# A change to a kernel

A Trainium2 kernel in raw Bass. Each change is traced through the code before it is run; then its result is given, and at the end why.

## The inputs

The reference program's inputs, by name, type and shape:

~~~text
L0_attn_x: float32 [8, 256, 128]
L0_attn_ln_g: float32 [128]
L0_attn_ln_b: float32 [128]
L0_attn_w1_w: float32 [128, 128]
L0_attn_w1_b: float32 [128]
L0_attn_v1_w: float32 [128, 128]
L0_attn_v1_b: float32 [128]
L0_attn_w2_w: float32 [128, 128]
L0_attn_w2_b: float32 [128]
L0_attn_conv_w: float32 [128, 1, 3]
L0_attn_A_log: float32 [128, 16]
L0_attn_D_skip: float32 [128]
L0_attn_W_dt: float32 [128, 128]
L0_attn_b_dt: float32 [128]
L0_attn_W_B: float32 [128, 16]
L0_attn_W_C: float32 [128, 16]
L0_ffn_Wqkv: float32 [6, 128, 3072]
L0_ffn_q_scale: float32 [6, 64]
L0_ffn_k_scale: float32 [6, 64]
L0_ffn_Wo: float32 [6, 1024, 128]
L0_ffn_ln_g: float32 [6, 128]
L0_ffn_ln_b: float32 [6, 128]
L0_ffn_W1: float32 [6, 128, 682]
L0_ffn_b1: float32 [6, 682]
L0_ffn_W2: float32 [6, 341, 128]
L0_ffn_b2: float32 [6, 128]
~~~

## The kernel

This version passes the check below. Parts that the changes do not touch are left out, as marked.

~~~python
from contextlib import ExitStack
import numpy as np
import concourse.bass as bass
from concourse import mybir
F32 = mybir.dt.float32
BF16 = mybir.dt.bfloat16
F32R = mybir.dt.float32r
ALU = mybir.AluOpType
ACT = mybir.ActivationFunctionType
AX = mybir.AxisListType
P = 128
BATCH, SEQ = 8, 256
HEADS, DH = 16, 64
PAIRS = HEADS // 2
WIN = 32
NWIN = SEQ // WIN
CHUNK_SEQS = 2
COLS = CHUNK_SEQS * SEQ
CHUNKS = BATCH // CHUNK_SEQS
TOKENS = BATCH * SEQ
DEPTH = 6
INNER = HEADS * DH
HIDDEN = int(P * 4 * 2 / 3)
HIDDEN_CUTS = [(a, min(P, HIDDEN - a)) for a in range(0, HIDDEN, P)]
STATES = 16
QK_SCALE = 8.0
EPS = 1e-5
SUBSTEPS = PAIRS
RING = 12
SCORES_LAG = SUBSTEPS + 2
EXP_LAG = SCORES_LAG + 1
TURN_LAG = SCORES_LAG + 2
VALUES_LAG = SCORES_LAG + 3
V_LAG = 5
PROBS = 3
# ... lines 36 to 41 stand in the diff
C_MASK = C_STAY
C_SPREAD = C_MASK + NWIN * 2 * WIN
C_END = C_SPREAD + GROUPS * P
V_QS, V_KS, V_G, V_B, V_B2, V_BA, V_BG, V_END = 0, 1, 2, 3, 4, 5, 8, 11
M_G, M_B, M_W1B, M_V1B, M_W2B, M_D, M_BDT, M_CONV, M_ALOG, M_END = 0, 1, 2, 3, 4, 5, 6, 7, 10, 26
def norm_row(p, which):
    return 32 * (2 * (p % 2) + which) + 2 * (p // 2)
class Waits:
    def __init__(self, engine):
        self.engine, self.passed = engine, {}
    def wait_ge(self, sem, value):
        if value > self.passed.get(sem, 0):
            self.passed[sem] = value
            self.engine.wait_ge(sem, value)
ITEMS = DEPTH * CHUNKS
# ... lines 57 to 60 left out
class Step:
    def __init__(self, t):
# ... lines 63 to 71 left out
        self.norms = self.item(t, 8)
# ... lines 73 to 79 left out
        self.out_first = next(((self.item(t, at), i) for i, at in ((0, 14), (1, 16)) if self.item(t, at) is not None), None)
# ... lines 81 to 83 left out
        self.root = self.item(t, 24)
        self.hidden = next(((self.item(t, 25 + j), j) for j in range(len(HIDDEN_CUTS)) if self.item(t, 25 + j) is not None), None)
# ... lines 86 to 92 left out
        self.enter = (n + 1, p - 2) if n + 1 < CHUNKS and p in (2, 3, 4) else None
# ... lines 94 to 111 left out
class Banks:
    def __init__(self):
        self.of, self.uses = {}, []
        for c in range(CHUNKS):
            self.use(("turn", c), "x_kept", c + 1)
        for k in range(STACKS):
            self.stack(k)
            if k == 0:
                self.scan()
# ... lines 121 to 123 left out
        self.of[key] = len(self.uses)
# ... lines 125 to 130 left out
    def norm(self, key):
        self.use(("center", key), "ln_kept", LN_ORDER[key] + 1)
    def var(self, key):
        self.use(("var", key), "ln_var_kept", LN_ORDER[key] + 1)
    def stack(self, k):
        self.norm(("enter", k, 0))
        self.var(("enter", k, 0))
        for st in PLAN:
# ... lines 139 to 145 left out
            if st.var is not None:
                self.var(("ffn", k, st.var))
            if st.center is not None:
                self.norm(("ffn", k, st.center))
            if st.out_last is not None:
# ... lines 151 to 155 left out
            if st.ffn_out is not None:
                self.use(("ffn_out", k, st.ffn_out), "ffn_added", g + st.ffn_out + 1)
            if st.enter and st.enter[1] == 0:
                self.norm(("enter", k, st.enter[0]))
            if st.enter and st.enter[1] == 1:
                self.var(("enter", k, st.enter[0]))
# ... lines 162 to 164 left out
    def scan(self):
# ... lines 166 to 174 left out
    def side(self, what):
        if what is None:
# ... lines 177 to 181 left out
        elif i in (0, 3):
            self.norm(("scan", c, i // 3))
        elif i in (1, 4):
            self.var(("scan", c, i // 3))
# ... lines 186 to 189 left out
        elif i == 9:
            self.use(("m_dt", c), "m_z", c + 1)
            self.use(("m_bc", c), "m_bc_lo", c + 1)
LN_ORDER = {}
for _k in range(STACKS):
    for _key in [("enter", _k, c) for c in range(CHUNKS)] + [("ffn", _k, n) for n in range(ITEMS)]:
        LN_ORDER[_key] = len(LN_ORDER)
    if _k == 0:
        for _key in [("scan", c, i) for c in range(CHUNKS) for i in range(2)]:
            LN_ORDER[_key] = len(LN_ORDER)
LN_AFFINE = {}
for _key in LN_ORDER:
    if _key[0] == "ffn" or (_key[0] == "scan" and _key[2] == 1):
# ... lines 203 to 212 stand in the diff
half_added end_pe end_dve end_act end_pool
m_loaded m_a m_zeroed m_sel m_x1 m_v1 m_dt m_bc m_padded m_gate m_conv0 m_conv1 m_conv m_u m_z m_neg m_exp m_bc_hi m_bc_lo
m_corr m_ln m_corr1 m_ln1 m_step m_drive_in m_b m_c m_acc m_decay m_drive m_scan m_c_kept m_hc
m_skip m_gated m_last m_done out_turned out_kept out_stored""".split()
def macaron_kernel(nc, x_in, consts_in, vec_in, mvec_in, wqkv_in, wo_in, w1_in, w2_in,
                   mw_in, wb_in, out):
    ctx = ExitStack()
    with ctx:
        def sb(name, shape, dt=F32):
            return ctx.enter_context(nc.sbuf_tensor(name, shape, dt))
        def bank(name):
            return ctx.enter_context(nc.psum_tensor(name, [P, COLS], F32))
        S = {name: ctx.enter_context(nc.semaphore(name)) for name in SEMS}
        consts = sb("consts", [P, C_STAY])
        ident = consts[:, C_IDENT:C_IDENT + P]
        center = consts[:, C_CENTER:C_CENTER + P]
        mean = consts[:, C_MEAN:C_MEAN + 1].broadcast_to([P, P])
        tables = consts[:, C_TABLES:C_TABLES + 4 * SEQ].rearrange("p (i t) -> p i t", i=4)
        mask_bf = sb("mask_bf", [P, NWIN * 2 * WIN], BF16)
        ident_bf = sb("ident_bf", [P, P], BF16)
        vec = sb("vec", [P, DEPTH * V_END])
        x = sb("x", [P, TOKENS])
        xs = sb("xs", [P, BATCH, SEQ])
        wqk_raw = sb("wqk_raw", [P, 3, 2 * P])
        wqk_hi = sb("wqk_hi", [P, PAIRS, 2 * P], F32R)
        wqk_lo = sb("wqk_lo", [P, PAIRS, 2 * P], F32R)
        xs_hi = sb("xs_hi", [P, 2, COLS], F32R)
        xs_lo = sb("xs_lo", [P, 2, COLS], F32R)
        spread_sel = sb("spread_sel", [P, GROUPS * P], F32R)
        wv = sb("wv", [P, 2, INNER])
        wo = sb("wo", [P, PAIRS, P])
        w1 = sb("w1", [P, 2 * HIDDEN])
        w2 = sb("w2", [P, len(HIDDEN_CUTS), P])
        qk_ring = [sb("q_ring", [P, RING, COLS]), sb("k_ring", [P, RING, COLS])]
        v_buf = sb("v_buf", [P, 2, 2 * NWIN, 4 * DH])
# ... lines 248 to 253 stand in the diff
        k_inv = sb("k_inv", [P, WIN + COLS])
        inv_hi, inv_lo = sb("inv_hi", [P, COLS], F32R), sb("inv_lo", [P, COLS], F32R)
        att = sb("att", [P, PAIRS, COLS])
        row_max = sb("row_max", [P, 2, NWIN])
        row_sum = sb("row_sum", [P, 2, NWIN])
        probs = sb("probs", [P, PROBS, COLS])
# ... lines 260 to 266 stand in the diff
        scores = bank("scores")
        attp = [bank("attp0"), bank("attp1")]
        sums = bank("sums")
        general = [bank("general0"), bank("general1")]
        SIDE = ("q", "k")
        recast = att[:, 0:5, :].rearrange("p a c -> p (a c)")
        stage_v = qk_ring[0][:, 0:4, :].rearrange("p r (h d) -> p (r h) d", d=P)
        stage_out = qk_ring[1][:, 0:4, :].rearrange("p r (h d) -> p (r h) d", d=P)
        first_raw = att[:, PAIRS // 2:, :].rearrange("p a (b c) -> p (a b) c", c=2 * P)
        out_tiles = out.rearrange("b (h p) d -> p (b h) d", p=P)
        tiles = [qk_ring[k][:, i, :] for k in (0, 1) for i in range(RING)]
        m_xn, m_z, m_e, m_ln, m_corr, m_y = tiles[0:6]
        m_u, m_dt, m_dtu, m_gate = tiles[6:8], tiles[8:10], tiles[10:12], tiles[12:14]
# ... lines 280 to 294 left out
        def chunk(c):
            return x[:, c * COLS:(c + 1) * COLS]
# ... lines 297 to 300 left out
        def both(a):
            return a.unsqueeze(1).broadcast_to([P, CHUNK_SEQS, SEQ])
# ... lines 303 to 306 left out
        def spread_keys(y):
            return y.unsqueeze(2).broadcast_to([P, NWIN, 2 * WIN])
# ... lines 309 to 313 left out
        for k in range(STACKS):
            count += 1
            SHIFTED["enter", k, 0] = count
            for st in PLAN:
                for key in (("att", k, st.out_last), ("ffn", k, st.ffn_out), ("enter", k, st.enter[0] if st.enter and st.enter[1] == 2 else None)):
                    if key[2] is not None:
                        count += 1
                        SHIFTED[key] = count
        def shifted_for(k, n):
            return SHIFTED["enter", k, n] if n < CHUNKS else SHIFTED["ffn", k, n - CHUNKS]
        def sync_program(e):
# ... lines 325 to 331 left out
            e.dma_start(mw, mw_in.rearrange("m d n -> d m n")).then_inc(S["m_loaded"], 16)
            e.dma_start(wbc, wb_in).then_inc(S["m_loaded"], 16)
            e.dma_start(mvec, mvec_in).then_inc(S["m_loaded"], 16)
# ... lines 335 to 340 left out
        def sync_stack(e, w, k):
            for c in range(CHUNKS):
# ... lines 343 to 346 left out
                e.dma_start(base_dram[:, c * COLS:(c + 1) * COLS], chunk(c)).then_inc(S[f"base{c}_stored"], 16)
            if k == 0:
                w.wait_ge(S["bf16_consts"], 1)
            src = wqkv_in[0].rearrange("d (k p c) -> d k p c", k=3, c=P)
            for j in range(2):
                e.dma_start(first_raw[:, :, j * P:(j + 1) * P], src[:, j, :, :]).then_inc(S["first_loaded"], 16)
# ... lines 353 to 356 left out
            for st in PLAN:
                if st.now:
                    move_partners(e, w, k, *st.now, 0)
                if st.out_last is not None and st.out_last % CHUNKS == CHUNKS - 1 and st.out_last // CHUNKS + 1 < DEPTH:
                    load_wo(e, w, k, st.out_last // CHUNKS + 1)
                if st.ffn_out is not None and st.ffn_out % CHUNKS == CHUNKS - 1 and st.ffn_out // CHUNKS + 1 < DEPTH:
# ... lines 363 to 365 left out
                if st.load:
                    layer, p = st.load
                    w.wait_ge(S["wqk_lo"], (k * DEPTH + layer) * PAIRS + p - 2 if p >= 3 else (k * DEPTH + layer) * PAIRS)
                    src = wqkv_in[layer].rearrange("d (k c) -> d k c", k=3)[:, 0:2, p * P:(p + 1) * P]
                    e.dma_start(raw_of(p).rearrange("d (k c) -> d k c", k=2), src).then_inc(S["raw_loaded"], 16)
# ... lines 371 to 374 left out
            for c in range(CHUNKS):
# ... lines 376 to 379 left out
                e.dma_start(qk_ring[0][:, c, :], base_dram[:, c * COLS:(c + 1) * COLS]).then_inc(S[f"base{c}_loaded"], 16)
        def move_partners(e, w, k, n, p, which):
# ... lines 382 to 384 left out
            for r in range(0, P, WIN):
                to = r + WIN if r % DH == 0 else r - WIN
                e.dma_start(partner[to:to + WIN, which, :], sines[r:r + WIN, which, :]).then_inc(S[f"moved_{side}"], 16)
# ... lines 388 to 398 left out
        def load_w2(e, w, k, layer):
            w.wait_ge(S["ffn_done"], k * ITEMS + layer * CHUNKS)
            full = len(HIDDEN_CUTS) - 1
            src = w2_in[layer][0:full * P, :].rearrange("(j d) n -> d j n", d=P)
            e.dma_start(w2[:, 0:full, :], src).then_inc(S["w2_loaded"], 16)
# ... lines 404 to 435 left out
        def pe_center(e, w, key, src):
            g = pe_bank(w, ("center", key))
            e.matmul(g[:, :], center, src, start=True, stop=True).then_inc(S["ln_centered"], 1)
        def pe_var(e, w, key):
            g = pe_bank(w, ("var", key))
            w.wait_ge(S["ln_squared"], LN_ORDER[key] + 1)
            e.matmul(g[:, :], mean, rstd[:, :], start=True, stop=True).then_inc(S["ln_var"], 1)
        def pe_enter(e, w, k, c, stage):
            if stage == 0:
# ... lines 445 to 448 left out
                pe_center(e, w, ("enter", k, c), chunk(c))
            elif stage == 1:
                pe_var(e, w, ("enter", k, c))
# ... lines 452 to 469 left out
        def pe_values(e, w, k, n, s, blocks):
# ... lines 471 to 474 left out
            for kb in blocks:
                width = 2 * WIN if kb < NWIN - 1 else WIN
                for h in range(4):
                    lhs = v_buf[32 * h:32 * h + 32, n % 2, seq * NWIN + kb, group * DH:(group + 1) * DH]
                    rhs = probs_t[32 * h:32 * h + 32, b, kb * 64 + WIN:kb * 64 + WIN + width]
                    o = attp[h // 2][DH * (h % 2):DH * (h % 2) + DH, kb * WIN:kb * WIN + width]
# ... lines 481 to 483 left out
        def pe_scores(e, w, k, n, s):
# ... lines 485 to 490 left out
            for win in range(NWIN):
                for h in range(4):
                    slot, r0 = slot_of(n, 2 * group + h // 2), DH * (h % 2)
                    t0, back = seq * SEQ + win * WIN, WIN if win else 0
                    qw = qk_ring[0][r0:r0 + DH, slot, t0:t0 + WIN]
                    kw = qk_ring[1][r0:r0 + DH, slot, t0 - back:t0 + WIN]
                    o = scores[32 * h:32 * h + 32, win * 2 * WIN + WIN - back:(win + 1) * 2 * WIN]
                    done = e.matmul(o, qw, kw, start=False, stop=True, skip_group_check=True)
            done.then_inc(S["scored"], 1)
        def pe_sums(e, w, k, n, couple):
            m = k * ITEMS + n
            if couple == 0:
                w.wait_ge(S["sums_kept"], m)
# ... lines 504 to 507 left out
            done.then_inc(S["squares_summed"], 1)
        def pe_spread(e, w, k, n, group):
            g = pe_bank(w, ("spread", k, n, group))
            sel = spread_sel[:, group * P:(group + 1) * P]
            w.wait_ge(S["inv_lo"], k * ITEMS + n + 1)
            e.matmul(g[:, :], sel, inv_lo[:, :], start=True, stop=False)
            e.matmul(g[:, :], sel, inv_hi[:, :], start=False, stop=True).then_inc(S["norm_spread"], 1)
        def pe_v(e, w, k, n, p):
# ... lines 516 to 519 left out
            for j in range(2):
                win = 2 * p + j
                lhs = xs[:, c * CHUNK_SEQS + win // NWIN, (win % NWIN) * WIN:(win % NWIN + 1) * WIN]
# ... lines 523 to 526 left out
        def pe_hidden(e, w, k, n, j):
# ... lines 528 to 530 left out
            w.wait_ge(S["ln_affine"], LN_AFFINE["ffn", k, n])
# ... lines 532 to 541 left out
        def tensor_stack(e, w, k):
            pe_enter(e, w, k, 0, 0)
            pe_enter(e, w, k, 0, 1)
            for st in PLAN:
# ... lines 546 to 555 left out
                if st.var is not None:
                    pe_var(e, w, ("ffn", k, st.var))
                if st.now:
                    pe_project(e, w, k, *st.now, 1)
                if st.values:
                    pe_values(e, w, k, *st.values, range(0, NWIN))
                if st.center is not None:
                    w.wait_ge(S["shifted"], SHIFTED["att", k, st.center])
                    pe_center(e, w, ("ffn", k, st.center), chunk_xs(st.center % CHUNKS))
                if st.out_last is not None:
                    pe_out(e, w, k, st.out_last, 2)
                if st.hidden:
                    pe_hidden(e, w, k, *st.hidden)
                if st.ffn_out is not None:
                    pe_ffn_out(e, w, k, st.ffn_out)
                if st.enter:
# ... lines 572 to 578 stand in the diff
            e.tensor_copy(mask_bf[:, :], recast[:, 0:C_SPREAD - C_MASK])
            e.tensor_copy(spread_sel[:, :], recast[:, C_SPREAD - C_MASK:C_END - C_STAY])
            w.wait_ge(S["consts_loaded"], 16)
            e.tensor_copy(ident_bf[:, :], ident).then_inc(S["bf16_consts"], 1)
            for c in range(CHUNKS):
                w.wait_ge(S["x_turned"], c + 1)
                e.tensor_copy(chunk(c), general_of(("turn", c))[:, :]).then_inc(S["x_kept"], 1)
            vector_stack(e, w, 0)
            e.drain().then_inc(S["end_dve"], 1)
            meet(w, 0)
            vector_scan(e, w)
            e.drain().then_inc(S["end_dve"], 1)
            meet(w, 1)
# ... lines 592 to 596 left out
        def dve_center(e, w, key):
            i = LN_ORDER[key]
            w.wait_ge(S["ln_centered"], i + 1)
            w.wait_ge(S["ln_scaled"], i)
            wait_xn_read(w, i)
            e.tensor_copy(centered[:, :], general_of(("center", key))[:, :]).then_inc(S["ln_kept"], 1)
        def wait_xn_read(w, i):
            before = next((key for key, at in LN_ORDER.items() if at == i - 1), None)
            if before and before[0] == "ffn":
                w.wait_ge(S["value_done"], (before[1] * ITEMS + before[2]) * 3 + 3)
            elif before and before in LN_AFFINE:
                w.wait_ge(S["ln_affine"], LN_AFFINE[before])
        def dve_var(e, w, key):
# ... lines 610 to 628 stand in the diff
            g, scale = by_seq(proj[which][:, :]), vcol(layer, V_QS + which)
            w.wait_ge(S["vec_loaded"], 16)
            w.wait_ge(S[f"squared_{side}"], i + 1)
            w.wait_ge(S[f"moved_{side}"], 64 * i)
            e.scalar_tensor_tensor(out=by_seq(sines[:, which, :]), in0=g, scalar=scale, in1=both(tables[:, 2 * which + 1, :]),
                                   op0=ALU.mult, op1=ALU.mult).then_inc(S[f"sin_{side}"], 1)
            held = n * PAIRS + p - RING
            if held >= 0:
                w.wait_ge(S["scored"], (k * ITEMS + held // PAIRS) * SUBSTEPS + 2 * (held % PAIRS // 2) + 2)
            e.scalar_tensor_tensor(out=by_seq(qk_ring[which][:, slot_of(n, p), :]), in0=g, scalar=scale,
                                   in1=both(tables[:, 2 * which, :]), op0=ALU.mult, op1=ALU.mult).then_inc(S[f"cos_{side}"], 1)
        def dve_split_pair(e, w, k, layer, p, raw):
            i = (k * DEPTH + layer) * PAIRS + p
            w.wait_ge(S["wqk_hi"], i + 1)
            e.tensor_tensor(wqk_lo[:, p, :], raw, wqk_hi[:, p, :].bitcast(F32), ALU.subtract).then_inc(S["wqk_lo"], 1)
        def dve_split_tokens(e, w, k, n):
            m = k * ITEMS + n
            src = chunk_xs(n % CHUNKS).rearrange("p s t -> p (s t)")
            w.wait_ge(S["xs_hi"], m + 1)
            e.tensor_tensor(xs_lo[:, n % 2, :], src, xs_hi[:, n % 2, :].bitcast(F32), ALU.subtract).then_inc(S["xs_lo"], 1)
        def dve_out(e, w, k, n, i):
            m, c = k * ITEMS + n, n % CHUNKS
            w.wait_ge(S["out_projected"], m * 3 + i + 1)
            w.wait_ge(S["shifted"], shifted_for(k, n))
            w.wait_ge(S["att_added"], m * 3 + i)
            e.tensor_tensor(chunk(c), chunk(c), general_of(("project", k, n, i))[:, :], ALU.add).then_inc(S["att_added"], 1)
        def dve_norms(e, w, k, n):
# ... lines 656 to 673 stand in the diff
            e.tensor_tensor(inv_lo[:, :], inv_norm[:, :], inv_hi[:, :].bitcast(F32), ALU.subtract).then_inc(S["inv_lo"], 1)
        def dve_k_inv(e, w, k, n, group):
            i = (k * ITEMS + n) * GROUPS + group
            w.wait_ge(S["norm_spread"], i + 1)
            w.wait_ge(S["k_norms_off"], 2 * i)
            e.tensor_copy(k_inv[:, WIN:], general_of(("spread", k, n, group))[:, :]).then_inc(S["k_inv_kept"], 1)
        def dve_scores(e, w, k, n, s):
            i, seq = (k * ITEMS + n) * SUBSTEPS + s, s % CHUNK_SEQS
            y = probs[:, i % PROBS, :]
            start = k_inv[:, seq * SEQ:seq * SEQ + 1]
            keys = bass.AP(start.tensor, start.offset, [list(start.ap[0]), [WIN, NWIN], [1, 2 * WIN]])
            w.wait_ge(S["scored"], i + 1)
            w.wait_ge(S["probs_turned"], i - PROBS + 1)
# ... lines 687 to 703 left out
        def dve_sum_inv(e, w, k, n, s):
            i, b = (k * ITEMS + n) * SUBSTEPS + s, s % 2
            w.wait_ge(S["row_sum"], i + 1)
            e.reciprocal(row_sum[:, b, :], row_sum[:, b, :]).then_inc(S["row_inv"], 1)
# ... lines 708 to 720 left out
        def dve_ffn_add(e, w, k, n):
            w.wait_ge(S["ffn_done"], k * ITEMS + n + 1)
            w.wait_ge(S["shifted"], SHIFTED["att", k, n])
            e.scalar_tensor_tensor(out=chunk(n % CHUNKS), in0=general_of(("ffn_out", k, n))[:, :], scalar=vcol(n // CHUNKS, V_B2),
                                   in1=chunk(n % CHUNKS), op0=ALU.add, op1=ALU.add).then_inc(S["ffn_added"], 1)
        def vector_stack(e, w, k):
            for stage in range(3):
                dve_enter(e, w, k, 0, stage)
            for p in range(2):
                dve_split_pair(e, w, k, 0, p, first_raw[:, p, :])
            dve_split_tokens(e, w, k, 0)
            for st in PLAN:
                if st.spread:
# ... lines 734 to 741 stand in the diff
                    dve_rotate(e, w, k, *st.now, 0)
                if st.scores:
                    dve_scores(e, w, k, *st.scores)
                if st.turn:
                    dve_turn(e, w, k, *st.turn)
                if st.scores:
                    dve_max(e, w, k, *st.scores)
                if st.exps:
                    dve_sums(e, w, k, *st.exps)
                if st.norms_back is not None:
                    dve_norms_low(e, w, k, st.norms_back)
                if st.scores:
                    dve_sub(e, w, k, *st.scores)
                if st.split is not None:
                    dve_split_tokens(e, w, k, st.split)
                if st.center is not None:
                    dve_center(e, w, ("ffn", k, st.center))
# ... lines 759 to 762 left out
                if st.out_last is not None:
# ... lines 764 to 766 left out
                if st.var is not None:
                    dve_var(e, w, ("ffn", k, st.var))
# ... lines 769 to 773 left out
                if st.ffn_out is not None:
                    dve_ffn_add(e, w, k, st.ffn_out)
                if st.first_split is not None:
                    dve_split_pair(e, w, k, 0, st.first_split, first_raw[:, st.first_split, :])
                if st.enter:
                    dve_enter(e, w, k, *st.enter)
            for c in range(CHUNKS):
                w.wait_ge(S[f"base{c}_loaded"], 16 * (k + 1))
                w.wait_ge(S["shifted"], SHIFTED["ffn", k, ITEMS - CHUNKS + c])
                e.scalar_tensor_tensor(out=chunk(c), in0=chunk(c), scalar=0.5, in1=qk_ring[0][:, c, :], op0=ALU.mult, op1=ALU.add)\
                    .then_inc(S["half_added"], 1)
        def scalar_program(e):
            w = Waits(e)
            scalar_stack(e, w, 0)
            e.drain().then_inc(S["end_act"], 1)
            meet(w, 0)
            scalar_scan(e, w)
# ... lines 791 to 799 stand in the diff
            e.activation(dst[0:64, :, :], src[0:64, :, :], ACT.Copy)
            e.activation(dst[64:P, :, 1:SEQ], src[64:P, :, 0:SEQ - 1], ACT.Copy).then_inc(S["shifted"], 1)
# ... lines 802 to 808 stand in the diff
            i, side = (k * ITEMS + n) * PAIRS + p, SIDE[which]
            w.wait_ge(S[f"proj_{side}"], i + 1)
            w.wait_ge(S["squares_summed"], i // 2)
            e.activation(squares[:, (2 * p + which) % 4, :], proj[which][:, :], ACT.Square).then_inc(S[f"squared_{side}"], 1)
        def act_split_pair(e, w, k, layer, p, raw):
            w.wait_ge(S["proj_k"], ((k * ITEMS + layer * CHUNKS) - 1) * PAIRS + p + 1 if layer else k * ITEMS * PAIRS)
            e.activation(wqk_hi[:, p, :], raw, ACT.Copy).then_inc(S["wqk_hi"], 1)
        def act_split_tokens(e, w, k, n):
            src = chunk_xs(n % CHUNKS).rearrange("p s t -> p (s t)")
            w.wait_ge(S["shifted"], shifted_for(k, n))
            if n >= 2:
                w.wait_ge(S["proj_k"], (k * ITEMS + n - 1) * PAIRS)
            e.activation(xs_hi[:, n % 2, :], src, ACT.Copy).then_inc(S["xs_hi"], 1)
        def act_v(e, w, k, n, p):
            m = k * ITEMS + n
            w.wait_ge(S["v_projected"], m * PAIRS + p + 1)
            if n >= 2:
                w.wait_ge(S["valued"], (m - 1) * SUBSTEPS)
            e.activation(v_buf[:, n % 2, 2 * p:2 * p + 2, :], general_of(("v", k, n, p)).rearrange("p (w c) -> p w c", w=2), ACT.Copy)\
# ... lines 828 to 846 stand in the diff
            a, m = HIDDEN_CUTS[j]
            w.wait_ge(S["gate_done"], (k * ITEMS + n) * 3 + j + 1)
            w.wait_ge(S["ffn_done"], k * ITEMS + n)
            e.activation(hidden[0:m, j, :], general_of(("gate", k, n, j))[0:m, :], ACT.Gelu, bias=vcol(n // CHUNKS, V_BG + j)[0:m, :])\
                .then_inc(S["gelu_done"], 1)
        def act_att(e, w, k, n, s):
            group, seq = s // CHUNK_SEQS, s % CHUNK_SEQS
            w.wait_ge(S["valued"], (k * ITEMS + n) * SUBSTEPS + s + 1)
            w.wait_ge(S["out_projected"], (k * ITEMS + n - 1) * 3 + (1, 2, 3, 3)[group] if k + n else 0)
            if k == 0 and n == 0:
                w.wait_ge(S["bf16_consts"], 1)
            if n == 0 and group >= 2:
                w.wait_ge(S["wqk_lo"], (k * DEPTH + 1) * PAIRS)
            for j in range(2):
                e.activation(att[:, 2 * group + j, seq * SEQ:(seq + 1) * SEQ], attp[j][:, 0:SEQ], ACT.Copy).then_inc(S["att_kept"], 1)
        def act_exp(e, w, k, n, s):
            i = (k * ITEMS + n) * SUBSTEPS + s
            y = probs[:, i % PROBS, :]
            w.wait_ge(S["q_norms_off"], i + 1)
            e.activation(y, y, ACT.Exp).then_inc(S["exponent"], 1)
        def scalar_stack(e, w, k):
            act_enter(e, w, k, 0, 2)
            w.wait_ge(S["first_loaded"], 32 * (k + 1))
            for p in range(2):
                act_split_pair(e, w, k, 0, p, first_raw[:, p, :])
            act_split_tokens(e, w, k, 0)
# ... lines 873 to 880 stand in the diff
                    act_exp(e, w, k, *st.exps)
                if st.v:
                    act_v(e, w, k, *st.v)
                if st.hidden:
                    act_gelu(e, w, k, *st.hidden)
                if st.load_split:
                    layer, p = st.load_split
                    w.wait_ge(S["raw_loaded"], 16 * ((k * (DEPTH - 1) + layer - 1) * PAIRS + p + 1))
                    act_split_pair(e, w, k, layer, p, raw_of(p))
                if st.norms_back is not None:
                    act_norms_high(e, w, k, st.norms_back)
                if st.first_split is not None:
                    act_split_pair(e, w, k, 0, st.first_split, first_raw[:, st.first_split, :])
                if st.split is not None:
# ... lines 895 to 898 left out
                    act_att(e, w, k, *st.values)
                if st.ffn_out is not None:
                    n = st.ffn_out
                    w.wait_ge(S["ffn_added"], k * ITEMS + n + 1)
                    w.wait_ge(S["ln_centered"], LN_ORDER["ffn", k, n] + 1)
                    act_shift(e, w, n % CHUNKS)
                if st.enter:
                    act_enter(e, w, k, *st.enter)
                if st.out_last is not None:
                    n = st.out_last
                    w.wait_ge(S["att_added"], (k * ITEMS + n) * 3 + 3)
                    w.wait_ge(S["v_projected"], (k * ITEMS + n + 1) * PAIRS)
                    w.wait_ge(S["xs_lo"], k * ITEMS + n + 1)
# ... lines 912 to 917 stand in the diff
            e.drain().then_inc(S["end_pool"], 1)
            meet(w, 0)
            gpsimd_scan(e, w)
            e.drain().then_inc(S["end_pool"], 1)
            meet(w, 1)
            gpsimd_stack(e, w, 1)
        def pool_square(e, w, key):
            i = LN_ORDER[key]
            w.wait_ge(S["ln_kept"], i + 1)
# ... lines 927 to 933 stand in the diff
            e.tensor_scalar(dst, centered[:, :], gain, bias, ALU.mult, ALU.add).then_inc(S["ln_affine"], 1)
        def pool_enter(e, w, k, c, stage):
            if stage == 0:
                pool_square(e, w, ("enter", k, c))
# ... lines 938 to 943 stand in the diff
            w.wait_ge(S[f"moved_{side}"], 64 * (i + 1))
            w.wait_ge(S[f"cos_{side}"], i + 1)
            e.tensor_tensor(y, y, partner[:, which, :], ALU.add).then_inc(S[f"rotated_{side}"], 1)
        def pool_scores(e, w, k, n, s):
            m, seq = k * ITEMS + n, s % CHUNK_SEQS
            i = m * SUBSTEPS + s
            y = cube(probs[:, i % PROBS, :])
            scale = q_scale8[:, n % 2, s // CHUNK_SEQS, seq * NWIN:(seq + 1) * NWIN]
            w.wait_ge(S["max_off"], i + 1)
            w.wait_ge(S["q_scaled"], (m + 1) * 4)
            e.tensor_tensor(y, y, spread_keys(scale), ALU.mult).then_inc(S["q_norms_off"], 1)
        def pool_probs(e, w, k, n, s):
            i, b = (k * ITEMS + n) * SUBSTEPS + s, s % 2
            y = cube(probs[:, i % PROBS, :])
            w.wait_ge(S["row_inv"], i + 1)
            e.tensor_tensor(y, y, spread_keys(row_sum[:, b, :]), ALU.mult).then_inc(S["probs_done"], 1)
        def gpsimd_stack(e, w, k):
# ... lines 961 to 966 stand in the diff
                    pool_probs(e, w, k, *st.turn)
                if st.added:
                    pool_rotate(e, w, k, *st.added, 0)
                if st.added:
                    pool_rotate(e, w, k, *st.added, 1)
                if st.enter:
                    pool_enter(e, w, k, *st.enter)
                if st.root is not None:
                    key = ("ffn", k, st.root)
                    pool_scale(e, w, key, centered[:, :])
                    layer = st.root // CHUNKS
                    w.wait_ge(S["vec_loaded"], 16)
                    pool_affine(e, w, key, centered[:, :], vcol(layer, V_G), vcol(layer, V_B))
                if st.center is not None:
                    pool_square(e, w, ("ffn", k, st.center))
# ... lines 982 to 995 left out
        def tensor_scan(e, w):
            def linear(name, c, m, rhs):
                g = pe_bank(w, (name, c))
                w.wait_ge(S["m_loaded"], 48)
# ... lines 1000 to 1006 left out
            def do(kind, c, i):
                k = c % 2
                if kind == "state":
# ... lines 1010 to 1013 left out
                    for row, g, name in ((i, b_bank[b], "m_b"), (STATES + i, c_bank[b], "m_c")):
                        if name == "m_c":
                            w.wait_ge(S["m_c_kept"], at - 1)
                        sel = row_sel[:, row:row + 1].broadcast_to([P, P])
# ... lines 1018 to 1027 left out
                elif i in (0, 3):
                    if i == 3:
                        w.wait_ge(S["ln_scaled"], LN_ORDER["scan", c, 0] + 1)
                    pe_center(e, w, ("scan", c, i // 3), m_xn if i else chunk(c))
                elif i in (1, 4):
                    pe_var(e, w, ("scan", c, i // 3))
                elif i == 6:
                    w.wait_ge(S["ln_affine"], LN_AFFINE["scan", c, 1])
# ... lines 1036 to 1044 left out
        def vector_scan(e, w):
            e.tensor_copy(row_sel, ident[:, 0:2 * STATES]).then_inc(S["m_sel"], 1)
            def do(kind, c, i):
# ... lines 1048 to 1063 left out
                        w.wait_ge(S["m_last"], c)
                        e.scalar_tensor_tensor(out=m_y, in0=m_u[k], scalar=mcol(M_D), in1=acc_bank[k][:, :], op0=ALU.mult, op1=ALU.add)\
                            .then_inc(S["m_skip"], 1)
                        w.wait_ge(S["m_skip"], c + 1)
                        w.wait_ge(S["m_gate"], c + 1)
                        e.tensor_tensor(m_y, m_y, m_gate[k], ALU.mult).then_inc(S["m_gated"], 1)
                    elif i == 3:
                        w.wait_ge(S["m_last"], c + 1)
                        e.scalar_tensor_tensor(out=chunk(c), in0=general_of(("m_last", c))[:, :], scalar=mcol(M_W2B), in1=chunk(c),
                                               op0=ALU.add, op1=ALU.add).then_inc(S["m_done"], 1)
                elif kind == "added":
                    return
                elif i in (0, 3):
                    dve_center(e, w, ("scan", c, i // 3))
# ... lines 1078 to 1084 stand in the diff
                    w.wait_ge(S["m_conv"], c)
                    w.wait_ge(S["m_loaded"], 48)
                    e.tensor_scalar(padded[:, :, 1:SEQ + 1], by_seq(general_of(("m_x1", c))[:, :]), mcol(M_W1B), None, ALU.add)\
                        .then_inc(S["m_padded"], 1)
                elif i == 8:
                    u3 = by_seq(m_u[k])
                    w.wait_ge(S["m_padded"], c + 1)
                    if c >= 2:
                        w.wait_ge(S["m_skip"], c - 1)
                    e.tensor_scalar(u3, padded[:, :, 0:SEQ], mcol(M_CONV), None, ALU.mult).then_inc(S["m_conv0"], 1)
                    w.wait_ge(S["m_conv0"], c + 1)
                    e.scalar_tensor_tensor(out=u3, in0=padded[:, :, 1:SEQ + 1], scalar=mcol(M_CONV + 1), in1=u3, op0=ALU.mult, op1=ALU.add)\
                        .then_inc(S["m_conv1"], 1)
# ... lines 1098 to 1129 left out
        def scalar_scan(e, w):
            w.wait_ge(S["m_loaded"], 48)
            e.activation(neg_a, mvec[:, M_ALOG:M_ALOG + STATES], ACT.Exp).then_inc(S["m_a"], 1)
            w.wait_ge(S["m_a"], 1)
            e.mul(neg_a, neg_a, -1.0).then_inc(S["m_a"], 1)
            w.wait_ge(S["m_a"], 2)
            def do(kind, c, i):
                k = c % 2
                if kind == "state":
                    at, b = c * STATES + i, i % 2
                    w.wait_ge(S["m_step"], c + 1)
                    w.wait_ge(S["m_scan"], (at - 1) * CHUNK_SEQS)
                    e.activation(decay[b], m_dt[k], ACT.Exp, scale=neg_a[:, i:i + 1]).then_inc(S["m_decay"], 1)
                    w.wait_ge(S["m_c"], at + 1)
                    w.wait_ge(S["m_hc"], at - 1)
                    e.activation(c_kept[b], c_bank[b][:, :], ACT.Copy).then_inc(S["m_c_kept"], 1)
# ... lines 1146 to 1152 stand in the diff
                        w.wait_ge(S["m_gated"], c - 1)
                    e.activation(m_gate[k], general_of(("m_v1", c))[:, :], ACT.Silu, bias=mcol(M_V1B)).then_inc(S["m_gate"], 1)
                elif i == 8:
                    w.wait_ge(S["m_conv"], c + 1)
                    e.activation(m_u[k], m_u[k], ACT.Silu).then_inc(S["m_u"], 1)
                elif i == 10:
                    w.wait_ge(S["m_neg"], c + 1)
                    e.activation(m_e, m_e, ACT.Exp).then_inc(S["m_exp"], 1)
                    w.wait_ge(S["m_bc"], c + 1)
                    if c >= 2:
                        w.wait_ge(S["m_c"], (c - 1) * STATES)
                    e.activation(bc_hi[k], general_of(("m_bc", c))[:, :], ACT.Copy).then_inc(S["m_bc_hi"], 1)
                elif i == 11:
# ... lines 1166 to 1168 left out
        def gpsimd_scan(e, w):
            e.memset(padded, 0.0).then_inc(S["m_zeroed"], 1)
            def do(kind, c, i):
                if kind == "state":
                    at, b = c * STATES + i, i % 2
                    w.wait_ge(S["m_c_kept"], at + 1)
                    w.wait_ge(S["m_scan"], (at + 1) * CHUNK_SEQS)
                    w.wait_ge(S["m_acc"], at - 1)
                    e.tensor_tensor(m_hc[b], hstate[b], c_kept[b], ALU.mult).then_inc(S["m_hc"], 1)
                elif kind in ("finish", "added"):
                    return
                elif i in (0, 3):
                    pool_square(e, w, ("scan", c, i // 3))
                elif i == 2:
                    w.wait_ge(S["m_v1"], c)
                    pool_scale(e, w, ("scan", c, 0), m_xn)
                elif i == 5:
                    key = ("scan", c, 1)
                    w.wait_ge(S["ln_centered"], LN_ORDER[key] + 1)
                    pool_scale(e, w, key, centered[:, :])
                    pool_affine(e, w, key, m_xn, mcol(M_G), mcol(M_B))
            each_side(do)
        block = ctx.enter_context(nc.Block())
        @block.sync
        def _(e):
            sync_program(e)
        @block.tensor
        def _(e):
            tensor_program(e)
        @block.vector
        def _(e):
            vector_program(e)
        @block.scalar
        def _(e):
            scalar_program(e)
        @block.gpsimd
        def _(e):
            gpsimd_program(e)
def constants():
# ... lines 1208 to 1213 left out
    half = np.arange(0, DH, 2, dtype=f)
    inv_freq = (f(1) / f(10000) ** (half / f(DH))).astype(f)
# ... lines 1216 to 1218 left out
    base = ((half + f(0.4 * DH)) / f(1.4 * DH)).astype(f)
    power = ((t - SEQ // 2) / f(WIN // 2)).astype(f)
    scale = base[None, :] ** power[:, None]
    scale = np.concatenate([scale, scale], -1).astype(f)
    inv = (f(1) / scale).astype(f)
    sign = np.where(np.arange(DH) < DH // 2, f(1), f(-1))
    tables = [np.cos(freqs) * scale, np.sin(freqs) * scale * sign, np.cos(freqs) * inv, np.sin(freqs) * inv * sign]
    for i, y in enumerate(tables):
        c[:, C_TABLES + i * SEQ:C_TABLES + (i + 1) * SEQ] = np.tile(y.T.astype(f), (2, 1))
    i = np.arange(P)[:, None, None] % WIN
    w = np.arange(NWIN)[None, :, None]
    j = np.arange(2 * WIN)[None, None, :]
    seen = np.where(j < WIN, (j >= i) & (w > 0), j - WIN <= i)
    c[:, C_MASK:C_SPREAD] = np.where(seen, f(0), f(-1e30)).reshape(P, -1)
    for head in range(HEADS):
        c[norm_row(head // 2, 1) + head % 2, C_SPREAD + head * WIN:C_SPREAD + (head + 1) * WIN] = 1
# ... lines 1235 to 1261 left out
~~~

## The check

Each version is built for the chip and then run in the instruction-level simulator with its race detector on. The run must end, and the outputs must be finite and agree with the reference within bounds. A version can fail by a data race, a semaphore race, a deadlock, NaN or inf, wrong values, a read of memory that it has not written, or a refusal by the build. The simulator fills memory that was never written with NaN and refuses most reads of bytes that still belong to an earlier tile.

## Change 1, to the kernel above

~~~diff
--- before.py
+++ after.py
@@ -36,6 +36,7 @@
 GROUPS = HEADS // 4
 ITEM_WINS = CHUNK_SEQS * NWIN
 NORM_ROWS = 2 * GROUPS
+Q_SCALES = 4
 C_IDENT, C_CENTER, C_MEAN, C_SUMSEL = 0, P, 2 * P, 2 * P + 1
 C_TABLES = C_SUMSEL + 64
 C_STAY = C_TABLES + 4 * SEQ
@@ -203,10 +204,10 @@
         LN_AFFINE[_key] = len(LN_AFFINE) + 1
 BANKS = Banks()
 SEMS = """consts_loaded recast_loaded vec_loaded bf16_consts ones_set shift_zeroed x_loaded x_turned x_kept
-ln_centered ln_kept ln_squared ln_var ln_var_kept ln_var_turned ln_inv ln_rstd ln_rstd_turned ln_scaled ln_affine
+ln_centered ln_kept ln_squared ln_var ln_var_kept ln_rstd half_set ln_scaled ln_affine
 shifted raw_loaded first_loaded wqk_hi wqk_lo wv0_loaded wv1_loaded wo_loaded w1_loaded w2_loaded
 xs_hi xs_lo proj_q proj_k squared_q squared_k cos_q cos_k sin_q sin_k moved_q moved_k rotated_q rotated_k
-squares_summed sums_kept sums_turned sums_inverted q_scaled k_root k_norms_turned inv_hi inv_lo
+squares_summed sums_kept sums_turned sums_inverted q_scaled inv_hi inv_lo
 v_projected v_kept norm_spread k_inv_kept scored k_norms_off row_max max_off q_norms_off exponent row_sum row_inv
 probs_done probs_turned valued att_kept out_projected att_added gate_done gelu_done value_done hidden_done
 ffn_done ffn_added base0_stored base1_stored base2_stored base3_stored base0_loaded base1_loaded base2_loaded base3_loaded
@@ -248,6 +249,7 @@
         squares = sb("squares", [P, 4, COLS])
         sines = sb("sines", [P, 2, COLS])
         partner = sb("partner", [P, 2, COLS])
+        half = sb("half", [P, 1])
         inv_norm = sb("inv_norm", [P, COLS])
         norm_t = sb("norm_t", [P, ITEM_WINS, WIN])
         q_scale8 = sb("q_scale8", [P, 2, GROUPS, ITEM_WINS])
@@ -260,7 +262,6 @@
         probs_t = sb("probs_t", [P, 2, COLS])
         centered = sb("centered", [P, COLS])
         rstd = sb("rstd", [P, COLS])
-        var_t = norm_t
         hidden = sb("hidden", [P, len(HIDDEN_CUTS), COLS])
         base_dram = nc.dram_tensor("base_dram", [P, TOKENS], F32).ap()
         proj = [bank("proj_q"), bank("proj_k")]
@@ -572,7 +573,6 @@
                     pe_enter(e, w, k, *st.enter)
                 if st.out_first:
                     pe_out(e, w, k, *st.out_first)
-        turned = {"norms": 0, "roots": 0}
         def vector_program(e):
             w = Waits(e)
             w.wait_ge(S["recast_loaded"], 16)
@@ -610,19 +610,9 @@
             i = LN_ORDER[key]
             w.wait_ge(S["ln_var"], i + 1)
             e.tensor_scalar(rstd[:, :], general_of(("var", key))[:, :], EPS, None, ALU.add).then_inc(S["ln_var_kept"], 1)
-            w.wait_ge(S["ln_var_kept"], i + 1)
-            w.wait_ge(S["ln_rstd_turned"], i)
-            w.wait_ge(S["k_norms_turned"], turned["norms"])
-            e.transpose(var_t.rearrange("p w k -> p (w k)"), rstd[:, :]).then_inc(S["ln_var_turned"], 1)
-            w.wait_ge(S["ln_var_turned"], i + 1)
-            e.reciprocal(var_t[:, :, 0:1], var_t[:, :, 0:1]).then_inc(S["ln_inv"], 1)
-        def dve_root(e, w, key):
-            i = LN_ORDER[key]
-            w.wait_ge(S["ln_rstd"], i + 1)
-            e.transpose(rstd[:, :], var_t[:, :, 0:1].broadcast_to([P, ITEM_WINS, WIN])).then_inc(S["ln_rstd_turned"], 1)
-            turned["roots"] = i + 1
         def dve_enter(e, w, k, c, stage):
-            (dve_center, dve_var, dve_root)[stage](e, w, ("enter", k, c))
+            if stage < 2:
+                (dve_center, dve_var)[stage](e, w, ("enter", k, c))
         def dve_rotate(e, w, k, n, p, which):
             m, side, layer = k * ITEMS + n, SIDE[which], n // CHUNKS
             i = m * PAIRS + p
@@ -656,18 +646,13 @@
             m = k * ITEMS + n
             w.wait_ge(S["squares_summed"], (m + 1) * (PAIRS // 2))
             w.wait_ge(S["inv_lo"], m)
+            w.wait_ge(S["sums_turned"], m)
             e.tensor_scalar(inv_norm[:, :], sums[:, :], 1e-24, None, ALU.max).then_inc(S["sums_kept"], 1)
-            w.wait_ge(S["sums_kept"], m + 1)
-            w.wait_ge(S["k_norms_turned"], m)
-            w.wait_ge(S["ln_rstd_turned"], turned["roots"])
-            e.transpose(norm_t.rearrange("p w h -> p (w h)"), inv_norm[:, :]).then_inc(S["sums_turned"], 1)
-            w.wait_ge(S["sums_turned"], m + 1)
-            e.reciprocal(norm_t[:, :, 0:NORM_ROWS], norm_t[:, :, 0:NORM_ROWS]).then_inc(S["sums_inverted"], 1)
         def dve_norms_back(e, w, k, n):
             m = k * ITEMS + n
-            w.wait_ge(S["k_root"], m + 1)
-            e.transpose(inv_norm[:, :], norm_t.rearrange("p w h -> p (w h)")).then_inc(S["k_norms_turned"], 1)
-            turned["norms"] = m + 1
+            w.wait_ge(S["sums_inverted"], m + 1)
+            w.wait_ge(S["q_scaled"], m * Q_SCALES)
+            e.transpose(norm_t.rearrange("p w h -> p (w h)"), inv_norm[:, :]).then_inc(S["sums_turned"], 1)
         def dve_norms_low(e, w, k, n):
             m = k * ITEMS + n
             w.wait_ge(S["inv_hi"], m + 1)
@@ -734,8 +719,6 @@
                     dve_k_inv(e, w, k, *st.spread)
                 if st.norms_back is not None:
                     dve_norms_back(e, w, k, st.norms_back)
-                if st.root is not None:
-                    dve_root(e, w, ("ffn", k, st.root))
                 if st.norms is not None:
                     dve_norms(e, w, k, st.norms)
                 if st.now:
@@ -791,9 +774,6 @@
             e.drain().then_inc(S["end_act"], 1)
             meet(w, 1)
             scalar_stack(e, w, 1)
-        def act_root(e, w, key):
-            w.wait_ge(S["ln_inv"], LN_ORDER[key] + 1)
-            e.activation(var_t[:, :, 0:1], var_t[:, :, 0:1], ACT.Sqrt).then_inc(S["ln_rstd"], 1)
         def act_shift(e, w, c):
             src, dst = by_seq(chunk(c)), chunk_xs(c)
             w.wait_ge(S["shift_zeroed"], 1)
@@ -802,7 +782,6 @@
         def act_enter(e, w, k, c, stage):
             if stage != 2:
                 return
-            act_root(e, w, ("enter", k, c))
             w.wait_ge(S["ln_scaled"], LN_ORDER["enter", k, c] + 1)
             act_shift(e, w, c)
         def act_square(e, w, k, n, p, which):
@@ -828,19 +807,17 @@
                 .then_inc(S["v_kept"], 1)
         def act_norms(e, w, k, n):
             m = k * ITEMS + n
-            w.wait_ge(S["sums_inverted"], m + 1)
+            w.wait_ge(S["sums_turned"], m + 1)
             if n >= 2:
                 w.wait_ge(S["q_norms_off"], (m - 1) * SUBSTEPS)
             for q in range(4):
                 h, r0 = q % 2, 2 * WIN * (q // 2)
                 src = norm_t[r0:r0 + WIN, :, h:NORM_ROWS:2].rearrange("p w g -> p g w")
-                e.activation(q_scale8[WIN * q:WIN * q + WIN, n % 2, :, :], src, ACT.Sqrt, scale=QK_SCALE * QK_SCALE)\
+                e.activation(q_scale8[WIN * q:WIN * q + WIN, n % 2, :, :], src, ACT.Copy, scale=QK_SCALE)\
                     .then_inc(S["q_scaled"], 1)
-            w.wait_ge(S["q_scaled"], (m + 1) * 4)
-            e.activation(norm_t[:, :, 0:NORM_ROWS], norm_t[:, :, 0:NORM_ROWS], ACT.Sqrt).then_inc(S["k_root"], 1)
         def act_norms_high(e, w, k, n):
             m = k * ITEMS + n
-            w.wait_ge(S["k_norms_turned"], m + 1)
+            w.wait_ge(S["sums_inverted"], m + 1)
             w.wait_ge(S["norm_spread"], m * GROUPS)
             e.activation(inv_hi[:, :], inv_norm[:, :], ACT.Copy).then_inc(S["inv_hi"], 1)
         def act_gelu(e, w, k, n, j):
@@ -873,8 +850,6 @@
             for st in PLAN:
                 if st.norms_back is not None:
                     act_norms(e, w, k, st.norms_back)
-                if st.root is not None:
-                    act_root(e, w, ("ffn", k, st.root))
                 if st.now:
                     act_square(e, w, k, *st.now, 0)
                 if st.exps:
@@ -912,6 +887,7 @@
                     act_shift(e, w, n % CHUNKS)
         def gpsimd_program(e):
             w = Waits(e)
+            e.memset(half[:, :], -0.5).then_inc(S["half_set"], 1)
             e.memset(k_inv[:, 0:WIN], 1.0).then_inc(S["ones_set"], 1)
             e.memset(xs[:, :, :], 0.0).then_inc(S["shift_zeroed"], 1)
             gpsimd_stack(e, w, 0)
@@ -927,7 +903,11 @@
             w.wait_ge(S["ln_scaled"], i)
             e.tensor_tensor(rstd[:, :], centered[:, :], centered[:, :], ALU.mult).then_inc(S["ln_squared"], 1)
         def pool_scale(e, w, key, dst):
-            w.wait_ge(S["ln_rstd_turned"], LN_ORDER[key] + 1)
+            i = LN_ORDER[key]
+            w.wait_ge(S["ln_var_kept"], i + 1)
+            w.wait_ge(S["half_set"], 1)
+            e.tensor_tensor(rstd[:, :], rstd[:, :], half[:, 0:1].broadcast_to([P, COLS]), ALU.pow).then_inc(S["ln_rstd"], 1)
+            w.wait_ge(S["ln_rstd"], i + 1)
             e.tensor_tensor(dst, centered[:, :], rstd[:, :], ALU.mult).then_inc(S["ln_scaled"], 1)
         def pool_affine(e, w, key, dst, gain, bias):
             w.wait_ge(S["ln_scaled"], LN_ORDER[key] + 1)
@@ -938,6 +918,11 @@
             elif stage == 2:
                 w.wait_ge(S[f"base{c}_stored"], 16 * (k + 1))
                 pool_scale(e, w, ("enter", k, c), chunk(c))
+        def pool_norms(e, w, k, n):
+            m = k * ITEMS + n
+            w.wait_ge(S["sums_kept"], m + 1)
+            w.wait_ge(S["half_set"], 1)
+            e.tensor_tensor(inv_norm[:, :], inv_norm[:, :], half[:, 0:1].broadcast_to([P, COLS]), ALU.pow).then_inc(S["sums_inverted"], 1)
         def pool_rotate(e, w, k, n, p, which):
             i, side = (k * ITEMS + n) * PAIRS + p, SIDE[which]
             y = qk_ring[which][:, slot_of(n, p), :]
@@ -961,6 +946,8 @@
             pool_enter(e, w, k, 0, 0)
             pool_enter(e, w, k, 0, 2)
             for st in PLAN:
+                if st.norms is not None:
+                    pool_norms(e, w, k, st.norms)
                 if st.exps:
                     pool_scores(e, w, k, *st.exps)
                 if st.turn:
@@ -1078,7 +1065,7 @@
                 elif i in (1, 4):
                     dve_var(e, w, ("scan", c, i // 3))
                 elif i in (2, 5):
-                    dve_root(e, w, ("scan", c, i // 3))
+                    return
                 elif i == 7:
                     w.wait_ge(S["m_x1"], c + 1)
                     w.wait_ge(S["m_zeroed"], 1)
@@ -1146,7 +1133,7 @@
                 elif kind in ("finish", "added"):
                     return
                 elif i in (2, 5):
-                    act_root(e, w, ("scan", c, i // 3))
+                    return
                 elif i == 7:
                     w.wait_ge(S["m_v1"], c + 1)
                     if c >= 2:
~~~

### Trace

1. Hunks in order.
- Adds `Q_SCALES = 4`.
- Drops seven semaphores (`ln_var_turned`, `ln_inv`, `ln_rstd_turned`, `k_root`, `k_norms_turned` among them), keeps `ln_rstd`, adds `half_set`.
- Adds SBUF `half` [P, 1]; removes alias `var_t = norm_t` and dictionary `turned`.
- `dve_var` loses transpose and reciprocal; `dve_root` goes; `dve_enter` has two stages.
- `dve_norms` keeps only the clamp; `dve_norms_back` transposes `inv_norm` into `norm_t`.
- The root call leaves `vector_stack`; `act_root` and its calls go.
- `act_norms` becomes a scaled Copy; `act_norms_high` waits on `sums_inverted`.
- Pool gets the `half` memset, a pow in `pool_scale`, new `pool_norms` and its call.
- The scan's root arms return.

2. Names. Does a printed line still use a removed name? `var_t`, `turned`, `ln_inv`, `ln_rstd_turned`, `k_root` and `k_norms_turned` occur only in minus lines. `Q_SCALES` is defined before use. In `dve_enter` and `act_enter`, stage 2 still has a defined result.

3. Operand legality. The pow takes `rstd` and `half[:, 0:1].broadcast_to([P, COLS])`, both SBUF and 128 partitions, shape [128, 512]. Pool touches no PSUM: the variance and the sums leave PSUM on Vector. A zero-step broadcast operand is only a read. The Trainium skill gives GPSIMD ordinary elementwise work but does not list pow by name; this leaves a small doubt about the build.

4. Space. `half` adds 4 bytes per partition before padding. The printed buffers add to about 215,700 bytes of 224 KiB (229,376). The growth is small, and the semaphore count falls.

5. Is `half` written before it is read? Pool's first instruction is the memset with `half_set` at 1, and both pow sites wait `half_set` >= 1. No other write exists. The value -0.5 gives x^-0.5.

6. LN chain for i = 0. Pool squares into `rstd` (`ln_squared` 1), PE reads it (`ln_var` 1), Vector waits `ln_var` >= 1 and overwrites it with var + EPS (`ln_var_kept` 1). Pool waits `ln_var_kept` >= 1, does pow in place (`ln_rstd` 1), waits `ln_rstd` >= 1, and multiplies (`ln_scaled` 1). The same-engine read after write is therefore closed by a semaphore. For i = 1 the square waits `ln_scaled` >= 1, so the old `rstd` was read. A middle key i has the same numbers shifted. Each semaphore of this chain rises by one per key, across enter, scan and ffn keys, and the single producers keep order through these waits.

7. Does the lost Vector transpose leave `centered` or the destination unprotected? `dve_center` still waits `ln_scaled` >= i and `wait_xn_read`. The write into `chunk(c)` waits `base{c}_stored`, and PE's read of it precedes `ln_centered`, `ln_kept`, `ln_squared`, `ln_var` and then `ln_var_kept`. For scan key (c, 0), `m_v1` >= c is still waited on; for (c, 1), `dst` is `centered` followed by the affine, which waits `ln_scaled`. PE's read of `m_xn` for that centering is covered by `ln_centered`.

8. Norm chain, m = 0. Vector clamps `sums` into `inv_norm` (`sums_kept` 1). Pool waits that and does pow in place (`sums_inverted` 1). Vector's transpose waits `sums_inverted` >= 1 and writes `norm_t` (`sums_turned` 1). ACT waits `sums_turned` >= 1 and makes four copies, `q_scaled` 4. `act_norms_high` waits `sums_inverted` >= 1; Vector then waits `inv_hi` >= 1 and subtracts.

9. Reuse at m = 1 and the last, m = 47. The clamp overwrites `inv_norm`: its readers are the transpose (`sums_turned` >= m), the high copy (before `inv_lo`, through `inv_hi`) and the low subtraction (`inv_lo` >= m). All three are waited on. The transpose overwrites `norm_t`: the readers are the four copies, closed by `q_scaled` >= m * `Q_SCALES`, which is 188 at m = 47. Exactly four increments come per item. `norm_t` is no longer shared with the LN path, so the removed cross waits protected nothing that remains.

10. Values. Formerly q_scale8 = sqrt(64 / s), now 8 * s^-0.5 by Copy with scale 8: equal. The slice `norm_t[r0:r0 + WIN, :, h:NORM_ROWS:2]` still sees 32x32-block-transposed sums, since pow commutes with the transpose. Key norms formerly went through a second transpose back; `inv_norm` now already lies in row order, so `pe_spread` reads the same rows. What of rows outside the first 8 of each 32? If their sums are zero (the selector lines are left out), they become (1e-24)^-0.5 = 1e12, finite, against zero selector entries. Formerly 1e-24 stood there. The product is 0 either way, and the split residual is finite, so no NaN arises.

11. LN values. Formerly 1/(var + EPS) was taken only in column 0 of each 32 block and broadcast, as `mean` spreads the variance over all partitions. Now all elements get pow, so every partition has the same factor.

12. Deadlock at the item's turn. `norms` sits at offset 8. Pool now stops at the start of step 8n+8 until Vector's clamp. That clamp needs `squares_summed` 4(m+1), hence the squares of pair 7, issued at step 8n+7 (if `now` is offset p). Does this need Pool work later in step 8n+8? PE's score operands were rotated in earlier steps as far as the lags show, and `hidden` begins at 25, after `root` at 24. PE's exact order stands in lines left out; nothing printed closes a cycle.

13. Next, ACT at `norms_back` now waits for Vector's transpose of the same step, near that step's start on Vector. The old Vector code ran `dve_norms_back` before `dve_norms`, yet needed its result through ACT, so `norms_back` is a later step. Vector before it has only `dve_k_inv`, whose spread needs `inv_lo` of its item. ACT's earlier steps supply what Vector needs. The transpose's own wait, `q_scaled` >= 4m, concerns the preceding item. No cycle appears.

14. WAR on `q_scale8`: slot n % 2, with `q_norms_off` >= (m - 1) * 8 for n >= 2. For m = 2 that is 8, all scores of item 0. Those end at about step 18 against `norms_back` after step 24, so Pool's new stop does not hold them back.

15. Start and end. In `gpsimd_stack`, stage 0 then stage 2 of enter 0 run first; Vector does center and var, ACT waits `ln_scaled` and shifts. This order can finish. In the scan, the returning arms on Vector and ACT leave Pool's `ln_var_kept` wait, raised at i in (1, 4), before (2, 5).

16. Weighing. No race or value fault was found. The riskiest new access is the in-place pow on `inv_norm` with its three readers, closed by `sums_inverted` going forward and by `w.wait_ge(S["sums_turned"], m)` with `inv_lo` going back. Residual doubt lies in the unseen PE step order and in pow on Pool. The forecast is a pass.

Verdict before the run: it passes the check (chance of passing: 84 in 100).

### Result

The version failed with a data race.

~~~text
RaceCondition: Single-core race (core 0)
READ(v_buf) without proper synchronization with prior op WRITE(v_buf) that updates m_loaded to 48, but this READ only waited on m_loaded >= 0. The prior op is SDMA packets on HWDGE queue of SP (qSPDynamicHW) engines 0,1,2,3,4,5,6,7,8,9,10,11,12,13,14,15 (#1622 on engine 0).
Prior Instruction I-2506 :  SP DMACopy out=[dt.float32@v_buf_set+4864:[[8192, 128], [1, 26]]] in=[dt.float32@in_mvec_set:[[26, 128], [1, 26]]] queue=qSPDynamicHW mode=Copy oob_is_err=True cce_op=AluOpType.bypass single_packet=False ant_dge_precooked=True  update:S[m_loaded]+=16
Current Instruction I-63015 :  PL TensorScalarPtr wait:S[ln_scaled]>=30 out=[dt.float32@q_ring_set:[[6144, 128], [1, 512]]] in=[dt.float32@centered_set:[[512, 128], [1, 512]], dt.float32@v_buf_set+4864:[[8192, 128], [1, 1]], dt.float32@v_buf_set+4865:[[8192, 128], [1, 1]]] op0=AluOpType.mult reverse0=False op1=AluOpType.add reverse1=False apply_transpose=False is_tensor_scalar_addr=False is_scalar_tensor_tensor=False is_tensor_tensor_scan=False negate_second_output=False  update:S[ln_affine]++1
~~~

## Trying a fix

The current instruction is the Pool `tensor_scalar` in `pool_affine`. Its output in `q_ring` is `m_xn`, and its two scalars are `mcol(M_G)` and `mcol(M_B)`, in bytes of `v_buf` that the SP load of `mvec_in` fills. That prior DMA raises `m_loaded` to 48, and Pool has waited on it only for 0. Its wait `ln_scaled` >= 30 names key ("scan", 0, 1): 4 enter and 24 ffn keys precede the scan. Before the change the load was ordered indirectly: `scalar_scan` waits `m_loaded` >= 48 before `act_root`, and `ln_rstd` and then `ln_rstd_turned` carried that to Pool. The new `w.wait_ge(S["ln_var_kept"], i + 1)` in `pool_scale` bypasses ACT. Pool needs its own wait for 48 before the affine. Arm 5 is the only printed Pool code that reads `mvec`; `ffn` affines already wait `vec_loaded`.

~~~diff
--- before.py
+++ after.py
@@ -1174,4 +1174,5 @@
                     w.wait_ge(S["ln_centered"], LN_ORDER[key] + 1)
                     pool_scale(e, w, key, centered[:, :])
+                    w.wait_ge(S["m_loaded"], 48)
                     pool_affine(e, w, key, m_xn, mcol(M_G), mcol(M_B))
             each_side(do)
~~~

The full count of 48 covers all three scan loads, so both `mvec` columns have landed before the first affine, and `Waits` emits the wait once. The loads need nothing from this affine in the printed code, and ACT and Vector already wait for the same count, so a new deadlock is unlikely. No buffer or count changes. The remaining risk is a second ordering that the removed trips through ACT and Vector supplied to code in left-out lines. Chance of passing: 86 in 100.

The patched version passed the check.

The run bears out the missing `m_loaded` order and reports no second fault; the patched version was not run on a chip. The patch cures the fault: Pool itself now waits for the load before `pool_affine` reads its gain and bias. The change's new path through `ln_var_kept` stays whole, and no part of it is given up. The order added is the one the first affine needs, and the printed code shows no other place to mend.

## Why change 1 failed

The rule comes from the message and from the Trainium skill's DMA page: only the full completion count says that the data has landed, so here Pool's read of what the SP load wrote needs that count directly or through a chain of waits. Before the change Pool inherited it through ACT's square root. A chip has the same missing order and could use stale gain and bias; whether the load happens to land early enough is not run.

The trace in hindsight. Step 15 is where it went wrong: "the returning arms on Vector and ACT leave Pool's `ln_var_kept` wait" tested only that the scan can proceed, not what the removed arms ordered. Step 7 also stopped at `centered` and the destination; no step asked who writes `mcol(M_G)` and `mcol(M_B)`. For chunk 0, `w.wait_ge(S["m_v1"], c)` asks for 0 and orders nothing, and Vector's own `m_loaded` wait follows `m_x1`, which likely comes after the affine, since its matmul stands in left-out lines. Step 16 is misplaced too: it reports no race and calls the in-place pow on `inv_norm` the riskiest new access, but the access that raced is the affine's unchanged read of its two scalars.

Step 1 miscounts: the diff drops five semaphores, not seven (`ln_var_turned`, `ln_inv`, `ln_rstd_turned`, `k_root`, `k_norms_turned`); this has no bearing on the race.

To carry over. When a change removes a cross-engine hop, list every wait the dropped engine had already passed, and check that each later read or write on the engines behind the hop still gets the order it needs, directly or through another chain; DMA-loaded scalars are the case here. Test it at the first trip, where waits on a count of 0 order nothing.
